# A change to a kernel

A Trainium2 kernel in raw Bass. Each change is traced through the code before it is run; then its result is given, and at the end why.

## The inputs

From the reference program:

~~~python
kernel_name = 'mk_hybrid_d1_jaxref_r4_37da21'
~~~

The reference program's inputs, by name, type and shape:

~~~text
L0_attn_a_x: float32 [2, 2048, 256]
L0_attn_a_Wqkv: float32 [256, 192]
L0_attn_a_Wout: float32 [64, 256]
L0_attn_a_bout: float32 [256]
L0_attn_b_Wq: float32 [256, 256]
L0_attn_b_bq: float32 [256]
L0_attn_b_Wk: float32 [256, 256]
L0_attn_b_bk: float32 [256]
L0_attn_b_Wv: float32 [256, 256]
L0_attn_b_bv: float32 [256]
L0_attn_b_Wo: float32 [256, 256]
L0_attn_b_bo: float32 [256]
L0_ffn_ln_gamma: float32 [256]
L0_ffn_ln_beta: float32 [256]
L0_ffn_abel_w: float32 [256, 256]
L0_ffn_abel_b: float32 [256]
L0_ffn_moe_gate_w: float32 [256, 8]
L0_ffn_moe_gate_b: float32 [8]
L0_ffn_ew1: float32 [8, 256, 512]
L0_ffn_eb1: float32 [8, 512]
L0_ffn_ew2: float32 [8, 512, 256]
L0_ffn_eb2: float32 [8, 256]
L0_ffn_gens: float32 [3, 256, 256]
L0_ffn_gc_w: float32 [512, 1]
L0_ffn_gc_b: float32 [1]
~~~

## The kernel

This version passes the check below. Parts that the changes do not touch are left out, as marked.

~~~python
from contextlib import ExitStack
import concourse.bass as bass
from concourse import mybir
F32, F32R, BF16, I32 = mybir.dt.float32, mybir.dt.float32r, mybir.dt.bfloat16, mybir.dt.int32
ACT, ALU, AX = mybir.ActivationFunctionType, mybir.AluOpType, mybir.AxisListType
P = 128
EPS = 1e-5
BANK = 512
LOWEST = -3.0e38
def build(nc, d, out):
    B, N, C = d["L0_attn_a_x"].shape
    HD = d["L0_attn_a_Wout"].shape[0]
    E, _, H = d["L0_ffn_ew1"].shape
# ... lines 14 to 16 left out
    T = B * N
    NT = T // P
    BT = N // P
    KC = C // P
# ... lines 21 to 31 stand in the diff
        def sb(name, shape, dt=F32):
            return ctx.enter_context(nc.sbuf_tensor(name, shape, dt))
        taken = []
        def sem(name):
            taken.append(nc.alloc_semaphore(name))
            return taken[-1]
        def release(first):
            nc.clear_and_free_semaphores(taken[first:])
            del taken[first:]
            nc.all_engine_barrier()
        def under(name, shape, dt):
            with nc.sbuf_tensor(name, shape, dt) as t:
                return t
# ... lines 45 to 51 stand in the diff
        ab = sb("ab", [P, NT, C])
        ew1 = sb("ew1", [P, KC, E, H])
        queries = under("queries", [P, 2, KC, N], F32)
        ew2 = sb("ew2", [P, HC, E, C])
        abw = sb("abw", [P, KC, C + E])
        gcw = sb("gcw", [P, 2, C])
        gcb = sb("gcb", [P, 1])
        eb1p = sb("eb1p", [2 * QROW + E, H], BF16)
        eb2p = sb("eb2p", [2 * QROW + E, C], BF16)
        abbp = sb("abbp", [2 * QROW + 1, C + E], BF16)
        vbp = sb("vbp", [2 * QROW + 1, C], BF16)
        sel = sb("sel", [2 * QROW + E, E, P], BF16)
# ... lines 64 to 66 left out
        gam = sb("gam", [P, KC])
        ident = sb("ident", [P, P])
        identb = sb("identb", [P, P], BF16)
        causal = sb("causal", [P, P], BF16)
        tri = sb("tri", [P, P], BF16)
        onesb = sb("onesb", [P, P], BF16)
        onesf = sb("onesf", [1, P])
# ... lines 74 to 80 stand in the diff
        ctxm = sb("ctxm", [HD + 1, B, C])
        wout = sb("wout", [HD, C])
        hmask = sb("hmask", [HD, HD])
# ... lines 84 to 90 stand in the diff
        high2 = nc.dram_tensor("high2", (E, P, HC * C), F32).ap()
        xs_out = nc.dram_tensor("residual", (NG, P, GT * C), F32).ap()
        ab_out = nc.dram_tensor("dense", (NG, P, GT * C), F32).ap()
        x_in = sem("x_in")
        class Arena:
            def __init__(self, flat):
                self.flat, self.at = flat, 0
            def take(self, *shape, dt=F32, rows=P):
                n = 1
                for s in shape:
                    n *= s
                w = n if dt in (F32, I32) else (n + 1) // 2
                v = self.flat[0:rows, self.at:self.at + w]
                self.at += w
                assert self.at <= self.flat.shape[1], self.at
                if dt != F32:
                    v = v.bitcast(dt)
                if len(shape) == 2:
                    v = v.rearrange("p (a b) -> p a b", a=shape[0])
                if len(shape) == 3:
                    v = v.rearrange("p (a b c) -> p a b c", a=shape[0], b=shape[1])
                return v
        def flat(t):
            return t[:].rearrange("p a b -> p (a b)")
        wqkv = flat(ab)[:, NT * C - KC * 3 * HD:].rearrange("p (c n) -> p c n", c=KC)
        R = flat(xh)[:, 0:KC * C].rearrange("p (c j) -> p c j", c=KC)
        def cols(view, bc):
            return view.unsqueeze(len(view.shape)).to_broadcast(list(view.shape) + [bc])
        def f32r(view):
            return view.bitcast(F32R)
        def psum(b, n=1):
            return bank[:, b:b + n, :].rearrange("p a b -> p (a b)")
        def copy(eng, o, i, scale=1.0):
            return eng.activation(o, i, ACT.Copy, scale=scale)
        def weights():
# ... lines 126 to 133 left out
            a2 = Arena(w)
# ... lines 135 to 143 left out
            row = a2.take(2, C, rows=1)
            frow = a2.take(C + E, rows=1)
            rem = a2.take(H, rows=E)
            rem2 = a2.take(C, rows=E)
            p2 = a2.take(H, rows=E, dt=BF16)
            gsum = a2.take(NROT * KC)
            gmx, gall = a2.take(1), a2.take(1)
            thr = a2.take(24)
            cmp = a2.take(24)
            sf, scf, scale = a2.take(1), a2.take(1), a2.take(1)
# ... lines 154 to 163 stand in the diff
            g_mx, g_all, A_ok, AT_ps, AT_ok = sem("g_mx"), sem("g_all"), sem("A_ok"), sem("AT_ps"), sem("AT_ok")
            horner_ps, X_ok, s_ok = sem("horner_ps"), sem("X_ok"), sem("s_ok")
            A2_ps, A2_ok, A3_ps, A3_ok, A3T_ps, A3T_ok = (sem("A2_ps"), sem("A2_ok"), sem("A3_ps"), sem("A3_ok"),
                                                          sem("A3T_ps"), sem("A3T_ok"))
            poly_ok, b_ok = sem("poly_ok"), sem("b_ok")
            sq_T, ET_ok, sq_Y = sem("sq_T"), sem("ET_ok"), sem("sq_Y")
            rot_T, rot_TS, rot_Y, rot_ok = sem("rot_T"), sem("rot_TS"), sem("rot_Y"), sem("rot_ok")
            eb2_T, eb2_TS, eb2_Y = sem("eb2_T"), sem("eb2_TS"), sem("eb2_Y")
            at_ps, at_ok, vb_ok = sem("at_ps"), sem("at_ok"), sem("vb_ok")
# ... lines 173 to 177 left out
            with nc.Block() as block:
                @block.sync
                def _(sp):
# ... lines 181 to 194 left out
                    for h in range(2):
                        sp.dma_start(gcw[:, h, :], d["L0_ffn_gc_w"][(1 - h) * C:(2 - h) * C, :].rearrange("n o -> (o n)")
                                     .partition_broadcast(P)).then_inc(w_small, 16)
                    sp.dma_start(gcb[:], d["L0_ffn_gc_b"].partition_broadcast(P)).then_inc(w_small, 16)
                    sp.wait_ge(w_gens, 16)
                    for c in range(KC):
                        sp.dma_start(ew1[:, c, :, :], d["L0_ffn_ew1"][:, c * P:(c + 1) * P, :].rearrange("e p h -> p e h")
                                     ).then_inc(w_ew, 16)
# ... lines 203 to 211 stand in the diff
                    def then(ins):
                        nonlocal n
                        n += 1
                        ins.then_inc(order, 1)
                        pool.wait_ge(order, n)
                    def select(t, pattern, base, cm, op, fill):
                        return pool.affine_select(out=t, in_=t, compare_op=op, fill=fill, base=base, pattern=pattern,
                                                  channel_multiplier=cm)
# ... lines 220 to 226 stand in the diff
                    then(pool.memset(ident[:], 0.0))
                    select(ident[:], [[-1, P]], 0, 1, ALU.not_equal, 1.0).then_inc(consts, 1)
                    then(pool.memset(eye, 0.0))
                    select(eye, [[P, KC], [-1, C]], 0, 1, ALU.not_equal, 1.0).then_inc(consts, 1)
                    then(pool.memset(identb[:], 0.0))
                    select(identb[:], [[-1, P]], 0, 1, ALU.not_equal, 1.0).then_inc(consts, 1)
                    then(pool.memset(zero[:], 0.0))
                    pool.memset(zero[:, C + 1:], -1.0).then_inc(zero_ok, 1)
                    then(pool.memset(tri[:], 1.0))
                    select(tri[:], [[1, P]], 0, -1, ALU.is_gt, 0.0).then_inc(consts, 1)
# ... lines 237 to 251 left out
                    pool.partition_all_reduce(gall, gmx, P, bass.bass_isa.ReduceOp.max).then_inc(g_all, 1)
                @block.vector
                def _(v):
                    n = 0
                    def then(ins):
                        nonlocal n
                        n += 1
                        ins.then_inc(dve, 1)
                        v.wait_ge(dve, n)
                    def parts(o, src, width, rows):
# ... lines 262 to 268 left out
                    v.wait_ge(iotas, 7)
# ... lines 270 to 462 left out
        def after(eng, semaphore, value):
            if not isinstance(value, int) or value >= 1:
                eng.wait_ge(semaphore, value)
        class Norm:
            def __init__(self, name, arena, ring=2):
# ... lines 468 to 474 left out
                self.stats_ok, self.sums_ok = sem(name + "_stats"), sem(name + "_sums")
                self.var_ok, self.arg_ok, self.root_ok = sem(name + "_var"), sem(name + "_arg"), sem(name + "_root")
            def statistics(self, v, n, tiles):
# ... lines 478 to 483 left out
                v.tensor_tensor(dif, st[:, :, 1], st[:, :, 4], ALU.subtract).then_inc(self.sums_ok, 1)
                v.tensor_tensor(m2, st[:, :, 2], st[:, :, 5], ALU.add).then_inc(self.sums_ok, 1)
                v.wait_ge(self.sums_ok, 3 * (n + 1))
                v.scalar_tensor_tensor(dif, dif, 0.25, dif, ALU.mult, ALU.mult).then_inc(self.var_ok, 1)
                v.wait_ge(self.var_ok, 2 * n + 1)
                v.scalar_tensor_tensor(var, m2, 1.0 / C, dif, ALU.mult, ALU.add).then_inc(self.var_ok, 1)
                v.wait_ge(self.var_ok, 2 * n + 2)
                v.tensor_scalar(self.arg[u][:, 0, :], var, EPS, None, ALU.add).then_inc(self.arg_ok, 1)
                v.tensor_scalar(self.arg[u][:, 1, :], var, 1.0 + EPS, EPS * EPS, ALU.mult, ALU.add).then_inc(self.arg_ok, 1)
            def roots(self, pool, n, many=1):
                u = n % self.ring
                at = slice(u * 2 * GT, (u + many) * 2 * GT)
                pool.wait_ge(self.arg_ok, 2 * (n + many))
                pool.tensor_tensor(self.roots_[:, at], self.args[:, at], mhalf[:, 0:1].to_broadcast([P, many * 2 * GT]), ALU.pow).then_inc(self.root_ok, 1)
        qT = work[0:HD + 1, 0:T]
        route = Arena(work[:, WORK - ROUTE:WORK])
        zab = route.take(NT)
# ... lines 501 to 507 stand in the diff
        tails = route.take(E, dt=I32)
        def context():
            a = Arena(flat(ab))
            ln = [a.take(GT, C) for _ in range(2)]
            lnT = [a.take(KC, BANK) for _ in range(2)]
# ... lines 513 to 518 left out
            nb_ok, ln_ok, lnT_ps, lnT_ok = sem("a_nb"), sem("a_ln"), sem("a_lnT_ps"), sem("a_lnT")
            kvq_ps, vq_ok, kmax_ok, ksh_ok = sem("a_kvq_ps"), sem("a_vq"), sem("a_kmax"), sem("a_kshift")
            kexp_ok, ksum_ok, k_ok, ctx_ps = sem("a_kexp"), sem("a_ksum"), sem("a_k"), sem("a_ctx_ps")
            cm_ok, m_ps, ones_ok, m_ok = sem("a_cm"), sem("a_m_ps"), sem("a_ones"), sem("a_m")
# ... lines 523 to 526 left out
            fold_T, fold_TS, fold_Y, fold_ok = sem("fold_T"), sem("fold_TS"), sem("fold_Y"), sem("fold_ok")
# ... lines 528 to 530 left out
            high1_ok, rest1_ok, ew1_ok, rest2_ok = sem("high1"), sem("rest1"), sem("ew1"), sem("rest2")
            st_high = sem("high2_stored")
            st1 = [sem(f"low1_stored{k}") for k in range(2)]
            st2 = [sem(f"low2_stored{k}") for k in range(4)]
# ... lines 535 to 537 left out
            with nc.Block() as block:
                @block.sync
                def _(sp):
                    for n in range(2 * E):
# ... lines 542 to 548 left out
                        if n % 2:
                            sp.dma_start(high2[n // 2].rearrange("p (h c) -> p h c", h=HC), ew2[:, :, n // 2, :]).then_inc(st_high, 16)
# ... lines 551 to 556 left out
                def _(pool):
                    pool.memset(work[HD:HD + 1, 0:T], 1.0).then_inc(ones_ok, 1)
# ... lines 559 to 716 left out
        def mixture(r):
# ... lines 718 to 725 left out
            mine = a.take(2, GT, E)
            eq, cand = mine[:, 0], mine[:, 1]
            cnt = [a.take(GT, E, dt=BF16) for _ in range(2)]
# ... lines 729 to 751 stand in the diff
            if r == 0:
                att_ps, x1_ok = s("att_ps"), s("x1")
            nb_ok, xh_ok, res_ok = s("nb"), s("xh"), s("res")
            xT_ps, xT_ok, ab_ps, gelu_ok, lg_ok = s("xT_ps"), s("xT"), s("dense_ps"), s("gelu"), s("logits")
            dve, cnt_ok, rank_ps, pos_ok, slot_ok, rows_ok = (s("order"), s("cnt"), s("rank_ps"), s("pos"), s("slot"), s("rows"))
# ... lines 757 to 759 left out
            tails_ok, padded, texp_ok, scat = s("tails"), s("padded"), s("texp"), s("scattered")
            x_ld = [s(f"x_loaded{k}") for k in range(RING)]
            y_st, back_ok, zy_ok = s("y_scattered"), s("back"), s("zy")
            xrT_ps, xhigh_ok, xrT_ok, up_ps, hid_ok = s("xrT_ps"), s("xhigh"), s("xrT"), s("up_ps"), s("hid")
            low_ld = s("weights_loaded")
# ... lines 765 to 771 stand in the diff
            sab_ok = s("shut_dense")
            FIRST = 2 * RING - 1
            TURNS = (SLOTS - 1 - FIRST) // RING
            HALF = GT // 2
            assert GT == 4
            TAIL = FIRST + TURNS * RING
# ... lines 778 to 789 stand in the diff
                @block.vector
                def _(v):
                    n = 0
                    def then(ins):
                        nonlocal n
                        n += 1
                        ins.then_inc(dve, 1)
                        v.wait_ge(dve, n)
# ... lines 798 to 805 left out
                    def normalise(g):
# ... lines 807 to 814 left out
                        for t in range(GT):
                            v.tensor_scalar(xh[:, g * GT + t, 0:C], xs[:, g * GT + t, :], nrm.root[q][:, 1, t:t + 1],
                                            nb[u][:, 1, t:t + 1], ALU.mult, ALU.add).then_inc(xh_ok, 1)
# ... lines 818 to 824 left out
                    def choose(g):
# ... lines 826 to 829 left out
                        v.tensor_copy(xh[:, tiles(g), C], token[:, tiles(g)]).then_inc(rows_ok, 1)
                        v.tensor_scalar(xh[:, tiles(g), C + 1], i1, float(E), None, ALU.add).then_inc(rows_ok, 1)
# ... lines 832 to 834 left out
                        v.tensor_tensor(dtop[:, tiles(g)], m2, m1, ALU.subtract).then_inc(d_ok, 1)
# ... lines 836 to 840 left out
                    def locate(g):
                        v.wait_ge(rank_ps, g + 1)
                        pos = lg[g % 2]
                        v.tensor_tensor(pos, ranks,
                                        ebase[:].unsqueeze(1).to_broadcast([P, GT, E]), ALU.add).then_inc(pos_ok, 1)
# ... lines 846 to 849 left out
                    def dense_gate(g):
                        v.wait_ge(gelu_ok, g + 1)
                        for t in range(g * GT, (g + 1) * GT):
                            after(v, zab_ok, t)
                            v.scalar_tensor_tensor(prod, ab[:, t, :], 1.0, gcw[:, 1, :], ALU.mult, ALU.mult,
                                                   accum_out=zab[:, t:t + 1]).then_inc(zab_ok, 1)
# ... lines 856 to 869 left out
                        if 1 <= g < NG - 1:
                            dense_gate(g - 1)
                    v.wait_ge(tot_ps, 1)
# ... lines 873 to 883 stand in the diff
                    then(v.tensor_tensor(cmpt, sx, tincl[:, 0:E - 1].unsqueeze(1).to_broadcast([P, SLOTS, E - 1]), ALU.is_ge))
                    then(v.tensor_reduce(texpf, cmpt, AX.X, ALU.add))
                    v.tensor_copy(texp, texpf).then_inc(texp_ok, 1)
                    then(v.tensor_tensor(weight, cmpt, ntile[:, 0:E - 1].unsqueeze(1).to_broadcast([P, SLOTS, E - 1]), ALU.mult))
# ... lines 888 to 894 stand in the diff
                    v.tensor_copy(trow, row).then_inc(texp_ok, 1)
                    v.tensor_scalar(done, tincl, 1.0, None, ALU.max).then_inc(texp_ok, 1)
                    v.wait_ge(ed_ok, 1)
                    then(v.tensor_scalar(wts[:, :, 0], dtop, 1.0, None, ALU.add))
                    then(v.reciprocal(wts[:, :, 0], wts[:, :, 0]))
                    then(v.tensor_tensor(wts[:, :, 1], dtop, wts[:, :, 0], ALU.mult))
                    def copy_x(j, k, turn):
# ... lines 902 to 931 stand in the diff
                    gate_part(SLOTS - 1, SLOTS - 1)
                    def small(ins):
                        nonlocal n
                        n += 1
                        ins.then_inc(dve, 1)
                    def results(g, t):
                        if 0 <= g < NG:
                            q, i = res[g % RING], g * GT + t
                            v.wait_ge(y2_ok, i + 1)
                            v.scalar_tensor_tensor(q[:, t, 0, 0:C], q[:, t, 0, 0:C], gw2[g % 2][:, t, 0:1], q[:, t, 1, 0:C],
                                                   ALU.mult, ALU.add).then_inc(y1_ok, 1)
                    def whole(g, h):
                        if g >= 0:
# ... lines 945 to 947 left out
                            v.tensor_tensor(o, o, res[g % RING][:, h * HALF:(h + 1) * HALF, 0, 0:C], ALU.add).then_inc(x2_ok, 1)
                    for g in range(NG + 2):
                        u = g % 2
                        if g < NG:
                            v.wait_ge(y_ld[g % RING], 16 * (g // RING + 1))
# ... lines 953 to 971 left out
                            v.tensor_tensor(gw2[u], wts[:, tiles(g), :], cols(gate[u], 2), ALU.mult).then_inc(gate_ok, 1)
                            v.tensor_tensor(shut[u], z[u], gate[u], ALU.mult).then_inc(gate_ok, 1)
# ... lines 974 to 980 left out
                def _(pool):
                    for g in range(4):
                        nrm.roots(pool, g)
                    for h in range(NG):
# ... lines 985 to 987 left out
                        pool.wait_ge(slot_ok, h + 1)
                        for t in range(h * GT, (h + 1) * GT):
                            for k in range(2):
# ... lines 991 to 1012 stand in the diff
                            i = slice(g * GT + h * HALF, g * GT + (h + 1) * HALF)
                            pool.tensor_tensor(xs[:, i, :], xs[:, i, :], ab[:, i, :], ALU.add).then_inc(xab_ok, 1)
                @block.sync
                def _(sp):
# ... lines 1017 to 1021 left out
                    def fetch_weights(e):
# ... lines 1023 to 1025 left out
                        sp.dma_start(low1_in[:, e].rearrange("p c h -> p (c h)"), low1[e]).then_inc(low_ld, 16)
                        sp.dma_start(low2_in[:, e].rearrange("p h c -> p (h c)"), low2[e]).then_inc(low_ld, 16)
                        if r == 1:
                            sp.dma_start(ew2[:, :, e, :], high2[e].rearrange("p (h c) -> p h c", h=HC)).then_inc(low_ld, 16)
                    assert E == NG
                    EARLY = 3
                    for g in range(NG):
# ... lines 1033 to 1042 stand in the diff
                    sp.wait_ge(texp_ok, 3)
                    for g in range(NG):
                        if g < E - 1:
                            sp.wait_ge(dn_ps, sp.value_load(done[0:1, g:g + 1], min_val=1, max_val=SLOTS))
                        else:
                            sp.wait_ge(dn_ps, SLOTS)
# ... lines 1049 to 1055 stand in the diff
                        sp.dma_start(res[g % RING].rearrange("p t k c -> p t (k c)"), y[:, tiles(g), :]).then_inc(y_ld[g % RING], 16)
                    if r == 1:
                        o = out.rearrange("b (n p) c -> p (b n) c", p=P)
                        for g in range(NG):
# ... lines 1060 to 1063 left out
                def _(act):
                    for g in range(NG + 1):
                        if g < NG:
                            act.wait_ge(xT_ps, g + 1)
                            after(act, ab_ps, g - 1)
                            copy(act, xT[g % 2].rearrange("p c n -> p (c n)"), psum(2, 2)).then_inc(xT_ok, 1)
# ... lines 1070 to 1075 left out
                            copy(act, lg[g % 2], logits).then_inc(lg_ok, 1)
                        if g >= 1:
                            act.wait_ge(ab_ps, g)
                            act.activation(ab[:, tiles(g - 1), :].rearrange("p t c -> p (t c)"), psum(4, 2), ACT.Gelu
                                           ).then_inc(gelu_ok, 1)
                    act.wait_ge(d_ok, NG)
# ... lines 1082 to 1104 stand in the diff
                    for g in range(NG + 1):
                        h = g - 1
                        if g >= 1:
                            act.wait_ge(gate_ok, 2 * (h + 1))
                            for t in range(GT):
                                copy(act, res[h % RING][:, t, 1, 0:C], res[h % RING][:, t, 1, 0:C], gw2[h % 2][:, t, 1:2]).then_inc(y2_ok, 1)
# ... lines 1111 to 1113 left out
                        if g >= 1:
                            for t in range(GT):
                                i = h * GT + t
                                copy(act, ab[:, i, :], ab[:, i, :], shut[h % 2][:, t:t + 1]).then_inc(sab_ok, 1)
                @block.tensor
                def _(pe):
# ... lines 1120 to 1137 left out
                    def route(g):
# ... lines 1139 to 1148 left out
                    def rank(g):
# ... lines 1150 to 1154 left out
                        pe.matmul(o, onesb[:], run[g % 2].unsqueeze(1).to_broadcast([P, GT, E]), start=False, stop=False,
                                  skip_group_check=True)
# ... lines 1157 to 1165 left out
                    for g in range(NG + 1):
# ... lines 1167 to 1172 left out
                        if g < NG:
                            route(g)
                        if g >= 1:
                            rank(g - 1)
                        if g == 1:
                            dense(0)
                    pe.wait_ge(run_ok, NG)
# ... lines 1180 to 1225 stand in the diff
                            behind = before is not None
                            ahead = up(j, k, e, [] if is_last(j) else [j + 1])
                            if not is_last(j):
# ... lines 1229 to 1242 stand in the diff
            prob = [w.take(N) for _ in range(2)]
            pw = Arena(work[:, 2 * 2 * BANK:])
            ln = [pw.take(GT, C) for _ in range(2)]
            assert pw.at <= 2 * N
# ... lines 1247 to 1249 left out
            nb_ok, ln_ok, lnT_ps = sem("b_nb"), sem("b_ln"), sem("b_lnT_ps")
            whigh_ok, wlow_ok = sem("b_whigh"), sem("b_wlow")
            khigh_ok, klow_ok, qhigh_ok, vhigh_ok, phigh_ok = (sem("b_khigh"), sem("b_klow"), sem("b_qhigh"), sem("b_vhigh"),
                                                               sem("b_phigh"))
            q_ps, v_ps, q_ok, v_ok = sem("b_q_ps"), sem("b_v_ps"), sem("b_q"), sem("b_v")
            sc_ps, max_ok, exp_ok = sem("b_sc_ps"), sem("b_max"), sem("b_exp")
            pT_ps, pT_ok, pv_ok, inv_ok, x3_ok = sem("b_pT_ps"), sem("b_pT"), sem("b_pv"), sem("b_inv"), sem("b_x3")
            GB = NG // B
            chunks = [(b, i, c) for b in range(B) for i in range(BT) for c in range(i // GT + 1)]
            at = {x: n for n, x in enumerate(chunks)}
# ... lines 1260 to 1262 left out
            def weight(which, part, c, some):
# ... lines 1264 to 1268 left out
            with nc.Block() as block:
# ... lines 1270 to 1274 left out
                def _(v):
                    def normalise(g):
# ... lines 1277 to 1279 left out
                        v.scalar_tensor_tensor(nb[u], nrm.sum[u], -0.5, nrm.root[u][:, 0, :], ALU.mult, ALU.mult).then_inc(nb_ok, 1)
                        v.wait_ge(nb_ok, g + 1)
                        after(v, lnT_ps, g - 1)
                        for t in range(GT):
                            v.tensor_scalar(ln[u][:, t, :], xs[:, g * GT + t, :], nrm.root[u][:, 0, t:t + 1],
                                            nb[u][:, t:t + 1], ALU.mult, ALU.add).then_inc(ln_ok, 1)
                    def low_keys(g):
                        m = slice(g % GB * BANK, (g % GB + 1) * BANK)
                        v.wait_ge(khigh_ok, g + 1)
                        v.tensor_tensor(f32r(keys[:, 1, :, m]), bank[:, 0:2, :], keys[:, 0, :, m], ALU.subtract).then_inc(klow_ok, 1)
                    def low_queries_values(g):
# ... lines 1291 to 1293 left out
                        for c in range(KC):
                            v.scalar_tensor_tensor(f32r(queries[:, 1, c, m]), bank[:, 2 + c, :], qbias[:, c:c + 1], queries[:, 0, c, m],
                                                   ALU.add, ALU.subtract).then_inc(q_ok, 1)
                        v.wait_ge(vhigh_ok, g + 1)
                        ts = slice(l * GT, (l + 1) * GT)
                        v.tensor_tensor(f32r(values[:, 1, ts, :].rearrange("p t c -> p (t c)")), psum(4, 2),
                                        values[:, 0, ts, :].rearrange("p t c -> p (t c)"), ALU.subtract).then_inc(v_ok, 1)
# ... lines 1301 to 1371 left out
                def _(pe):
                    def split(o, left, right, start, stop):
                        for q, (x, y) in enumerate(((0, 0), (0, 1), (1, 0))):
                            last = pe.matmul(o, f32r(left(x)), f32r(right(y)), start=(start and q == 0), stop=(stop and q == 2),
                                             skip_group_check=True)
                        return last
# ... lines 1378 to 1483 left out
~~~

## The check

Each version is built for the chip and then run in the instruction-level simulator with its race detector on. The run must end, and the outputs must be finite and agree with the reference within bounds. A version can fail by a data race, a semaphore race, a deadlock, NaN or inf, wrong values, a read of memory that it has not written, or a refusal by the build. The simulator fills memory that was never written with NaN and refuses most reads of bytes that still belong to an earlier tile.

## Change 1, to the kernel above

~~~diff
--- before.py
+++ after.py
@@ -21,11 +21,13 @@
     HC = H // P
     GT = BANK // P
     NG = NT // GT
-    SLOTS = 2 * T // P + E - 1
-    REGION = T + P
+    TILE = 2 * P
+    SUB = TILE // P
+    SLOTS = 2 * T // TILE + E - 1
+    REGION = T + TILE
     CW = C + 2
     WORK = 7168
-    ROUTE = 669
+    ROUTE = 623
     QROW = 32
     ctx = ExitStack()
     with ctx:
@@ -45,7 +47,7 @@
         low1_in = under("low1_in", [P, E, KC, H], F32)
         xs = sb("xs", [P, NT, C])
         keys = under("keys", [P, 2, KC, N], F32)
-        rows = under("rows", [P, 2, 2, (KC + HC) * P], F32)
+        rows = under("rows", [P, 2 * 2 * (KC + HC) * TILE + 2 * KC * H], F32)
         xh = sb("xh", [P, NT, CW])
         values = under("values", [P, 2, BT, C], F32)
         low2_in = under("low2_in", [P, E, HC, C], F32)
@@ -74,7 +76,7 @@
         mhalf = sb("mhalf", [P, 2 * GT])
         eidx = sb("eidx", [P, E])
         ebase = sb("ebase", [P, E])
-        steps = sb("steps", [P, NT])
+        steps = sb("steps", [P, T // TILE])
         sidx = sb("sidx", [P, SLOTS])
         zero = sb("zero", [P, CW])
         token = sb("token", [P, NT])
@@ -84,7 +86,7 @@
         shares = under("shares", [P, 2, 2, BANK], F32)
         work = sb("work", [P, WORK])
         bank = ctx.enter_context(nc.psum_tensor("bank", [P, 8, BANK], F32))
-        xg = nc.dram_tensor("slots_in", (E * REGION + P, CW), F32).ap()
+        xg = nc.dram_tensor("slots_in", (E * REGION + TILE, CW), F32).ap()
         yg = nc.dram_tensor("results", (2 * T + 2 * P, CW), F32).ap()
         low1 = nc.dram_tensor("low1", (E, P, KC * H), F32).ap()
         low2 = nc.dram_tensor("low2", (E, P, HC * C), F32).ap()
@@ -154,10 +156,10 @@
             sqi = a2.take(1, dt=I32)
             ki = a2.take(24, dt=I32)
             ei, bi = a2.take(E, dt=I32), a2.take(E, dt=I32)
-            ti, ri, zi = a2.take(NT, dt=I32), a2.take(NT, dt=I32), a2.take(1, dt=I32)
+            ti, ri, zi = a2.take(T // TILE, dt=I32), a2.take(NT, dt=I32), a2.take(1, dt=I32)
             ji = a2.take(SLOTS, dt=I32)
             w_small, w_ew, w_gens, w_proj = sem("w_small"), sem("w_ew"), sem("w_gens"), sem("w_proj")
-            zero_ok, zeroed = sem("zero_ok"), sem("blank_tile")
+            zero_ok = sem("zero_ok")
             consts, iotas, order = sem("consts"), sem("iotas"), sem("pool_order")
             bsel_ok, beta_mm, row_ok = sem("bsel_ok"), sem("beta_mm"), sem("row_ok")
             dve = sem("dve_order")
@@ -203,9 +205,6 @@
                     for c in range(HC):
                         sp.dma_start(ew2[:, c, :, :], d["L0_ffn_ew2"][:, c * P:(c + 1) * P, :].rearrange("e p h -> p e h")
                                      ).then_inc(w_ew, 16)
-                    sp.wait_ge(zero_ok, 2)
-                    sp.dma_start(xg[E * REGION:E * REGION + P, :], zero[:]).then_inc(zeroed, 16)
-                    sp.wait_ge(zeroed, 16)
                 @block.gpsimd
                 def _(pool):
                     n = 0
@@ -220,7 +219,7 @@
                     pool.iota(ki, pattern=[[1, 24]], base=127, channel_multiplier=0).then_inc(iotas, 1)
                     pool.iota(ei, pattern=[[1, E]], base=-E, channel_multiplier=0).then_inc(iotas, 1)
                     pool.iota(bi, pattern=[[REGION, E]], base=0, channel_multiplier=0).then_inc(iotas, 1)
-                    pool.iota(ti, pattern=[[P, NT]], base=0, channel_multiplier=0).then_inc(iotas, 1)
+                    pool.iota(ti, pattern=[[TILE, T // TILE]], base=0, channel_multiplier=0).then_inc(iotas, 1)
                     pool.iota(ri, pattern=[[2 * P, NT]], base=0, channel_multiplier=2).then_inc(iotas, 1)
                     pool.iota(zi, pattern=[[0, 1]], base=2 * T, channel_multiplier=2).then_inc(iotas, 1)
                     pool.iota(ji, pattern=[[1, SLOTS]], base=0, channel_multiplier=0).then_inc(iotas, 1)
@@ -501,7 +500,7 @@
         oh = route.take(2 * NT, E, dt=BF16).rearrange("p (k t) e -> p k t e", k=2)
         dtop, wts = route.take(NT), route.take(NT, 2)
         slot = route.take(2, NT, dt=I32)
-        either = route.take(2 * SLOTS)
+        either = route.take(max(2 * SLOTS, C // 2))
         prod = either[:, 0:C // 2].bitcast(BF16)
         texp, trow = (either[:, q * SLOTS:(q + 1) * SLOTS].bitcast(I32) for q in range(2))
         texpf = route.take(SLOTS)
@@ -729,23 +728,26 @@
             run = [a.take(E, dt=BF16) for _ in range(2)]
             lg = [a.take(GT, E) for _ in range(2)]
             rt = Arena(work[:, 0:T])
-            ones, total = rt.take(NT), rt.take(E)
+            ones, total = rt.take(E), rt.take(E)
             done = rt.take(E, dt=I32)
             ntile, tincl, ends = rt.take(E), rt.take(E), rt.take(E)
-            cmpn, cmpt, weight = rt.take(E, NT), rt.take(SLOTS, E - 1), rt.take(SLOTS, E - 1)
+            cmpn, cmpt, weight = rt.take(E, T // TILE), rt.take(SLOTS, E - 1), rt.take(SLOTS, E - 1)
             tf, row, used = rt.take(SLOTS), rt.take(SLOTS), rt.take(SLOTS)
             z, gate, shut = ([rt.take(GT) for _ in range(2)] for _ in range(3))
             zz, gw2 = ([rt.take(GT, 2) for _ in range(2)] for _ in range(2))
             RING = 4
-            x = Arena(flat(xh))
-            x.take(2 * 2 * (KC + HC) * P)
-            xr = [x.take(CW) for _ in range(RING)]
-            xrT = [rows[:, u, :, 0:KC * P] for u in range(2)]
-            hid = [x.take(H) for _ in range(2)]
-            hidT = [rows[:, u, :, KC * P:] for u in range(2)]
-            yr = [x.take(CW) for _ in range(RING)]
-            junk = x.take(C)
-            back = [x.take(1, dt=I32) for _ in range(RING)]
+            parts = Arena(rows[:])
+            xrT = [parts.take(2, KC * TILE) for _ in range(2)]
+            hidT = [parts.take(2, HC * TILE) for _ in range(2)]
+            w1 = parts.take(2, KC * H)
+            x = Arena(flat(xh)[:, parts.at:])
+            back = [x.take(SUB, dt=I32) for _ in range(RING)]
+            free = Arena(work[:, T:WORK - ROUTE])
+            xr = [free.take(SUB, CW) for _ in range(RING)]
+            junk = free.take(C)
+            yr = [rt.take(SUB, CW) for _ in range(RING)]
+            hid = rt.take(HC * TILE)
+            pads = hid[:, 0:SUB * CW].rearrange("p (u c) -> p u c", u=SUB)
             cb = Arena(flat(xh))
             res = [cb.take(GT, 2 * CW).rearrange("p t (k c) -> p t k c", k=2) for _ in range(RING)]
             s = lambda name: sem(f"m{r}_" + name)
@@ -765,7 +767,8 @@
             WEIGHTS = 48 if r == 1 else 32
             spilled = [s(f"spilled{k}") for k in range(4)]
             BACK = 32 * NG // 4
-            hidT_ps, hhigh_ok, hidT_ok, dn_ps, y_ok = s("hidT_ps"), s("hhigh"), s("hidT"), s("down_ps"), s("y")
+            w1_high, w1_low = s("w1_high"), s("w1_low")
+            hhigh_ok, hidT_ok, dn_ps, y_ok = s("hhigh"), s("hidT"), s("down_ps"), s("y")
             y_ld = [s(f"results_loaded{k}") for k in range(RING)]
             z_ok, ez_ok, gate_ok, y2_ok, xab_ok, y1_ok, x2_ok, o_st = (
                 s("z"), s("ez"), s("gate"), s("y2"), s("xab"), s("y1"), s("x2"), s("stored"))
@@ -778,12 +781,16 @@
             ranks = bank[:, 7, 0:GT * E].rearrange("p (t e) -> p t e", t=GT)
             logits = bank[:, 6, 0:GT * E].rearrange("p (t e) -> p t e", t=GT)
             tiles = lambda g: slice(g * GT, (g + 1) * GT)
+            def slots(at):
+                return xg[bass.ds(at, TILE), :].rearrange("(u p) c -> p u c", p=P)
             def over_tiles(eng, step=None, run=None):
                 run = run or (lambda tiles: [step(*t) for t in tiles])
                 run([(j, j % RING, j // RING) for j in range(FIRST)])
                 with eng.Fori(0, TURNS) as i:
                     run([(i * RING + k, k % RING, i + k // RING) for k in range(FIRST, FIRST + RING)])
                 run([(j, j % RING, j // RING) for j in range(TAIL, SLOTS)])
+            def expert(eng, j):
+                return eng.value_load(texp[0:1, j:j + 1] if isinstance(j, int) else texp[0:1, bass.ds(j, 1)], min_val=0, max_val=E - 1)
             def is_last(j):
                 return isinstance(j, int) and j == SLOTS - 1
             with nc.Block() as block:
@@ -873,11 +880,14 @@
                     then(v.tensor_copy(total, bank[:, 6, 0:E]))
                     then(v.tensor_tensor(ends, total, ebase[:], ALU.add))
                     v.tensor_copy(tails, ends).then_inc(tails_ok, 1)
+                    for u in range(SUB):
+                        then(v.tensor_copy(pads[:, u, :], zero[:]))
+                    v.tensor_scalar(pads[:, 1, C:C + 1], zero[:, C:C + 1], -1.0, None, ALU.add).then_inc(tails_ok, 1)
                     for g in range(NG - 2, NG):
                         dense_gate(g)
                     v.wait_ge(zab_ok, NT)
                     then(v.memset(ones, 1.0))
-                    then(v.tensor_tensor(cmpn, cols(total, NT), steps[:].unsqueeze(1).to_broadcast([P, E, NT]), ALU.is_gt))
+                    then(v.tensor_tensor(cmpn, cols(total, T // TILE), steps[:].unsqueeze(1).to_broadcast([P, E, T // TILE]), ALU.is_gt))
                     then(v.tensor_reduce(ntile, cmpn, AX.X, ALU.add))
                     then(v.tensor_tensor_scan(tincl, ones[:, 0:E], ntile, 0.0, ALU.mult, ALU.add))
                     sx = cols(sidx[:], E - 1)
@@ -888,7 +898,7 @@
                     then(v.tensor_reduce(row, weight, AX.X, ALU.add))
                     then(v.tensor_tensor(row, sidx[:], row, ALU.subtract))
                     then(v.tensor_scalar(tf, texpf, float(REGION), float(-E * REGION), ALU.mult, ALU.add))
-                    then(v.scalar_tensor_tensor(row, row, float(P), tf, ALU.mult, ALU.add))
+                    then(v.scalar_tensor_tensor(row, row, float(TILE), tf, ALU.mult, ALU.add))
                     then(v.tensor_scalar(used, sidx[:], tincl[:, E - 1:E], None, ALU.is_lt))
                     then(v.tensor_tensor(row, row, used, ALU.mult))
                     then(v.tensor_scalar(row, row, float(E * REGION), None, ALU.add))
@@ -902,30 +912,39 @@
                         v.wait_ge(xhigh_ok, j + 1)
                         after(v, up_ps, j - 1)
                         q = xrT[k % 2]
-                        v.tensor_tensor(f32r(q[:, 1]), bank[:, k % 2, 0:C], q[:, 0], ALU.subtract).then_inc(xrT_ok, 1)
+                        v.tensor_tensor(f32r(q[:, 1]), bank[:, k % 2, 0:KC * TILE], q[:, 0], ALU.subtract).then_inc(xrT_ok, 1)
+                    def low_weights(j):
+                        e = expert(v, j)
+                        v.wait_ge(low_ld, e * WEIGHTS + WEIGHTS)
+                        after(v, up_ps, j)
+                        v.tensor_copy(f32r(w1[:, 1, :].rearrange("p (o c h) -> p o c h", o=1, c=KC)), low1_in[:, bass.ds(e, 1), :, :]
+                                      ).then_inc(w1_low, 1)
                     def route_back(j, k):
                         b = k % RING
-                        after(v, y_st, 16 * (j - RING + 1))
+                        after(v, y_st, 16 * SUB * (j - RING + 1))
                         e = texpf[:, j:j + 1] if isinstance(j, int) else texpf[:, bass.ds(j, 1)]
-                        v.scalar_tensor_tensor(back[b], xr[b][:, C + 1:], e, xr[b][:, C:C + 1], ALU.not_equal, ALU.add
+                        v.scalar_tensor_tensor(back[b], xr[b][:, :, C + 1], e, xr[b][:, :, C], ALU.not_equal, ALU.add
                                                ).then_inc(back_ok, 1)
                     def gate_part(j, k):
                         v.wait_ge(y_ok, j + 1)
-                        after(v, zy_ok, j)
-                        y = yr[k % RING]
-                        v.scalar_tensor_tensor(junk, y[:, 0:C], 1.0, gcw[:, 0, :], ALU.mult, ALU.mult,
-                                               accum_out=y[:, C:C + 1]).then_inc(zy_ok, 1)
+                        for u in range(SUB):
+                            after(v, zy_ok, SUB * j + u)
+                            y = yr[k % RING][:, u, :]
+                            v.scalar_tensor_tensor(junk, y[:, 0:C], 1.0, gcw[:, 0, :], ALU.mult, ALU.mult,
+                                                   accum_out=y[:, C:C + 1]).then_inc(zy_ok, 1)
                     def step(j, k, turn):
                         if not is_last(j):
+                            low_weights(j + 1)
                             copy_x(j + 1, k + 1, turn)
                         v.wait_ge(hhigh_ok, j + 1)
                         after(v, dn_ps, j - 1)
                         q = hidT[k % 2]
-                        v.tensor_tensor(f32r(q[:, 1]), bank[:, 4 + k % 2, :], q[:, 0], ALU.subtract).then_inc(hidT_ok, 1)
+                        v.tensor_tensor(f32r(q[:, 1]), hid, q[:, 0], ALU.subtract).then_inc(hidT_ok, 1)
                         if not isinstance(j, int) or j >= 1:
                             gate_part(j - 1, k - 1)
                         if not is_last(j):
                             route_back(j + 1, k + 1)
+                    low_weights(0)
                     copy_x(0, 0, 0)
                     route_back(0, 0)
                     over_tiles(v, step)
@@ -991,22 +1010,23 @@
                                 pool.indirect_dma_start(out=xg, out_offset=bass.IndirectOffsetOnAxis(ap=slot[:, k, t:t + 1], axis=0),
                                                         in_=xh[:, t, :], in_offset=None).then_inc(scat, 16)
                     pool.wait_ge(texp_ok, 2)
-                    pool.wait_ge(padded, 16 * E)
+                    pool.wait_ge(padded, 16 * (E + 1))
                     pool.wait_ge(scat, 16 * 2 * NT)
                     def fetch(j):
                         at = pool.value_load(trow[0:1, j:j + 1], min_val=0, max_val=E * REGION)
-                        pool.dma_start(xr[j % RING], xg[bass.ds(at, P), :]).then_inc(x_ld[j % RING], 16)
+                        pool.dma_start(xr[j % RING], slots(at)).then_inc(x_ld[j % RING], 16)
                     for j in range(RING):
                         fetch(j)
                     for j in range(SLOTS):
                         if j + RING < SLOTS:
                             pool.wait_ge(back_ok, j + 1)
                             fetch(j + RING)
-                        pool.wait_ge(zy_ok, j + 1)
+                        pool.wait_ge(zy_ok, SUB * (j + 1))
                         pool.wait_ge(back_ok, j + 1)
-                        after(pool, y_st, 16 * j)
-                        pool.indirect_dma_start(out=yg, out_offset=bass.IndirectOffsetOnAxis(ap=back[j % RING], axis=0),
-                                                in_=yr[j % RING], in_offset=None).then_inc(y_st, 16)
+                        after(pool, y_st, 16 * SUB * j)
+                        for u in range(SUB):
+                            pool.indirect_dma_start(out=yg, out_offset=bass.IndirectOffsetOnAxis(ap=back[j % RING][:, u:u + 1], axis=0),
+                                                    in_=yr[j % RING][:, u, :], in_offset=None).then_inc(y_st, 16)
                     for g in range(NG):
                         for h in range(2):
                             pool.wait_ge(sab_ok, GT * g + HALF * (h + 1))
@@ -1033,10 +1053,11 @@
                         spill(g)
                         if 0 <= g - 3 < EARLY:
                             fetch_weights(g - 3)
-                    sp.wait_ge(tails_ok, 1)
+                    sp.wait_ge(tails_ok, 2)
                     for e in range(E):
                         at = sp.value_load(tails[0:1, e:e + 1], min_val=e * REGION, max_val=e * REGION + T)
-                        sp.dma_start(xg[bass.ds(at, P), :], zero[:]).then_inc(padded, 16)
+                        sp.dma_start(slots(at), pads).then_inc(padded, 16)
+                    sp.dma_start(xg[E * REGION:E * REGION + TILE, :].rearrange("(u p) c -> p u c", p=P), pads).then_inc(padded, 16)
                     sp.wait_ge(x_ld[RING - 1], 16)
                     for e in range(EARLY, E):
                         fetch_weights(e)
@@ -1049,7 +1070,7 @@
                         sp.wait_ge(spilled[g % 4], BACK + 32 * (g // 4))
                         for o, i in ((xs, xs_out), (ab, ab_out)):
                             sp.dma_start(o[:, tiles(g), :].rearrange("p t c -> p (t c)"), i[g]).then_inc(spilled[g % 4], 16)
-                    sp.wait_ge(y_st, 16 * SLOTS)
+                    sp.wait_ge(y_st, 16 * SUB * SLOTS)
                     y = yg[0:2 * T, :].rearrange("(t p k) c -> p t (k c)", p=P, k=2)
                     for g in range(NG):
                         after(sp, x2_ok, 2 * (g - RING + 1))
@@ -1082,23 +1103,32 @@
                     act.activation(dtop, dtop, ACT.Exp).then_inc(ed_ok, 1)
                     def copy_y(j, k, turn):
                         act.wait_ge(dn_ps, j + 1)
-                        after(act, y_st, 16 * (j - RING + 1))
-                        copy(act, yr[k % RING][:, 0:C], bank[:, 6 + k % 2, 0:C]).then_inc(y_ok, 1)
+                        after(act, y_st, 16 * SUB * (j - RING + 1))
+                        copy(act, yr[k % RING][:, :, 0:C], bank[:, 6 + k % 2, :].rearrange("p (u c) -> p u c", u=SUB)).then_inc(y_ok, 1)
                     def high_x(j, k):
                         act.wait_ge(xrT_ps, j + 1)
                         after(act, up_ps, j - 1)
-                        copy(act, f32r(xrT[k % 2][:, 0]), bank[:, k % 2, 0:C]).then_inc(xhigh_ok, 1)
+                        copy(act, f32r(xrT[k % 2][:, 0]), bank[:, k % 2, 0:KC * TILE]).then_inc(xhigh_ok, 1)
+                    def high_weights(j):
+                        e = expert(act, j)
+                        after(act, up_ps, j)
+                        copy(act, f32r(w1[:, 0, :].rearrange("p (c o h) -> p c o h", c=KC, o=1)), ew1[:, :, bass.ds(e, 1), :]
+                             ).then_inc(w1_high, 1)
                     def step(j, k, turn):
+                        if not is_last(j):
+                            high_weights(j + 1)
                         act.wait_ge(up_ps, j + 1)
-                        after(act, hidT_ps, j - 1)
-                        act.activation(hid[k % 2], bank[:, 2 + k % 2, :], ACT.Gelu).then_inc(hid_ok, 1)
+                        after(act, hidT_ok, j)
+                        act.activation(hid, psum(2 + k % 2 * 2, 2), ACT.Gelu).then_inc(hid_ok, 1)
                         if not is_last(j):
                             high_x(j + 1, k + 1)
+                        act.wait_ge(hid_ok, j + 1)
+                        after(act, dn_ps, j - 1)
+                        copy(act, f32r(hidT[k % 2][:, 0]), hid).then_inc(hhigh_ok, 1)
                         if not isinstance(j, int) or j >= 1:
                             copy_y(j - 1, (k - 1) % RING, turn if k >= 1 else turn - 1)
-                        act.wait_ge(hidT_ps, j + 1)
-                        after(act, dn_ps, j - 1)
-                        copy(act, f32r(hidT[k % 2][:, 0]), bank[:, 4 + k % 2, :]).then_inc(hhigh_ok, 1)
+                    act.wait_ge(texp_ok, 1)
+                    high_weights(0)
                     high_x(0, 0)
                     over_tiles(act, step)
                     copy_y(SLOTS - 1, (SLOTS - 1) % RING, (SLOTS - 1) // RING)
@@ -1180,46 +1210,52 @@
                     pe.wait_ge(lg_ok, NG)
                     pe.matmul(bank[:, 6, 0:E], onesb[:], run[NG % 2], start=True, stop=True).then_inc(tot_ps, 1)
                     pe.wait_ge(texp_ok, 1)
-                    def expert(j):
-                        return pe.value_load(texp[0:1, j:j + 1] if isinstance(j, int) else texp[0:1, bass.ds(j, 1)],
-                                             min_val=0, max_val=E - 1)
-                    def split(o, rows, chunks, high, low):
-                        for c in range(chunks):
-                            hi, lo = (f32r(rows[:, q, c * P:(c + 1) * P]) for q in range(2))
-                            pe.matmul(o, hi, f32r(high(c)), start=(c == 0), stop=False)
-                            pe.matmul(o, hi, f32r(low(c)), start=False, stop=False)
-                            pe.matmul(o, lo, f32r(high(c)), start=False, stop=False)
+                    def split(o, left, right, first):
+                        for q, (x, y) in enumerate(((0, 0), (0, 1), (1, 0))):
+                            pe.matmul(o, f32r(left(x)), f32r(right(y)), start=(first and q == 0), stop=False, skip_group_check=True)
                     def turn_x(j, k, turn):
                         pe.wait_ge(x_ld[k % RING], turn * 16 + 16)
                         after(pe, xrT_ok, j - 1)
                         for c in range(KC):
-                            last = pe.transpose(bank[:, k % 2, c * P:(c + 1) * P], xr[k % RING][:, c * P:(c + 1) * P], ident[:])
+                            for u in range(SUB):
+                                last = pe.transpose(bank[:, k % 2, c * TILE + u * P:c * TILE + (u + 1) * P],
+                                                    xr[k % RING][:, u, c * P:(c + 1) * P], ident[:])
                         last.then_inc(xrT_ps, 1)
                     def up(j, k, e, load):
                         pe.wait_ge(low_ld, e * WEIGHTS + WEIGHTS)
+                        pe.wait_ge(w1_high, j + 1)
+                        pe.wait_ge(w1_low, j + 1)
                         pe.wait_ge(xrT_ok, j + 1)
                         after(pe, hid_ok, j - 1)
-                        o = bank[:, 2 + k % 2, :]
-                        split(o, xrT[k % 2], KC, lambda c: ew1[:, c, bass.ds(e, 1), :], lambda c: low1_in[:, bass.ds(e, 1), c, :])
-                        loaded = [expert(t) for t in load]
-                        pe.matmul(o, sel[:, bass.ds(e, 1), :], eb1p[:], start=False, stop=True).then_inc(up_ps, 1)
+                        own = bass.ds(e, 1)
+                        for m in range(HC):
+                            h = slice(m * P, (m + 1) * P)
+                            o = bank[:, 2 + k % 2 * 2 + m * TILE // BANK, m * TILE % BANK:m * TILE % BANK + TILE]
+                            for c in range(KC):
+                                split(o, lambda x: w1[:, x, c * H + m * P:c * H + (m + 1) * P],
+                                      lambda y: xrT[k % 2][:, y, c * TILE:(c + 1) * TILE], c == 0)
+                            if m == HC - 1:
+                                loaded = [expert(pe, t) for t in load]
+                            last = pe.matmul(o, eb1p[:, h], sel[:, own, 0:1].to_broadcast([2 * QROW + E, 1, TILE]), start=False, stop=True,
+                                             skip_group_check=True)
+                        last.then_inc(up_ps, 1)
                         return loaded
-                    def turn_h(j, k):
-                        pe.wait_ge(hid_ok, j + 1)
-                        after(pe, hidT_ok, j - 1)
-                        for c in range(HC):
-                            last = pe.transpose(bank[:, 4 + k % 2, c * P:(c + 1) * P], hid[k % 2][:, c * P:(c + 1) * P], ident[:])
-                        last.then_inc(hidT_ps, 1)
                     def down(j, k, e):
                         pe.wait_ge(hidT_ok, j + 1)
                         after(pe, y_ok, j - 1)
-                        o = bank[:, 6 + k % 2, 0:C]
-                        split(o, hidT[k % 2], HC, lambda c: ew2[:, c, bass.ds(e, 1), :], lambda c: low2_in[:, bass.ds(e, 1), c, :])
-                        pe.matmul(o, sel[:, bass.ds(e, 1), :], eb2p[:], start=False, stop=True).then_inc(dn_ps, 1)
+                        own = bass.ds(e, 1)
+                        for u in range(SUB):
+                            o = bank[:, 6 + k % 2, u * C:(u + 1) * C]
+                            for m in range(HC):
+                                at = m * TILE + u * P
+                                split(o, lambda x: hidT[k % 2][:, x, at:at + P],
+                                      lambda y: low2_in[:, own, m, :] if y else ew2[:, m, own, :], m == 0)
+                            last = pe.matmul(o, sel[:, own, :], eb2p[:], start=False, stop=True, skip_group_check=True)
+                        last.then_inc(dn_ps, 1)
                     kept = [pe.alloc_register(f"m{r}_expert{q}") for q in range(2)]
                     def run_tiles(run):
                         if isinstance(run[0][0], int) and run[0][0] == 0:
-                            e, before = expert(0), None
+                            e, before = expert(pe, 0), None
                         else:
                             e, before = (pe.snap(q, min_val=0, max_val=E - 1) for q in kept)
                         for j, k, turn in run:
@@ -1229,14 +1265,13 @@
                                 turn_x(j + 1, k + 1, turn + (k + 1) // RING)
                             if behind:
                                 down(j - 1, k - 1, before)
-                            turn_h(j, k)
                             before, e = e, ahead[0] if ahead else None
                         if e is not None:
                             pe.reg_mov(kept[0], e)
                             pe.reg_mov(kept[1], before)
                     turn_x(0, 0, 0)
                     over_tiles(pe, run=run_tiles)
-                    down(SLOTS - 1, SLOTS - 1, expert(SLOTS - 1))
+                    down(SLOTS - 1, SLOTS - 1, expert(pe, SLOTS - 1))
         def attention():
             w = Arena(work[:])
             w.take(2 * 2 * BANK)
~~~

### Trace

1. The hunks in order.
 - Constants: TILE=256, SUB=2, and new SLOTS, REGION and ROUTE.
 - `rows` becomes one flat [P, n] view under `xh`.
 - `steps` and `ti` take T//TILE columns; `xg` grows.
 - The blank-tile DMA and `zeroed` go.
 - `either` gets a floor of C//2.
 - Mixture arenas: `xrT`, `hidT` and `w1` in `rows`; `back` after them; `xr` and `junk` in work[T:]; `yr`, `hid` and `pads` in work[0:T].
 - Semaphores: `w1_high` and `w1_low` come in, `hidT_ps` goes. Helpers `slots` and `expert` are added.
 - Vector: pads, `low_weights`, two-part gate. Pool: two scatters per tile. Sync: pads DMAs plus a blank tile.
 - Scalar: `high_weights`, Gelu over two banks, copy of `hid`. Tensor: `up` yields transposed hidden rows, `turn_h` goes.

2. Sizes. `psum(2, 2)` feeding xT gives KC=2, C=256. The old `hid` [H] in one 512-column bank gives H=512, HC=4. The old ROUTE of 669 fits E=NG=8, T=4096, NT=32, SLOTS=71: 32+256+32+64+64+142+71+8=669. The new SLOTS is 32+7=39, and the sum is 32+256+32+64+64+128+39+8=623, the new constant.

3. Does `rows` fit? 4·6·256=6144, plus 2·2·512=2048, gives 8192 words. `xh` is 32·258=8256 words. `parts` takes 2048+4096+2048=8192, exactly. `back` takes 8 of the 64 words that remain.

4. Work arenas. `rt`: 48 + 128 + 273 + 273 + 117 + 24 + 32 = 895, `yr` 2064 makes 2959, `hid` 1024 makes 3983, below 4096. `free`: 7168-623-4096=2449 words; `xr` 2064 plus `junk` 256 is 2320. Both fit. `ones` has 8 columns and is read as `ones[:, 0:E]`.

5. Are pad destinations unique? Column C of `zero` starts at 2T+2p (`zi`), and column C+1 is -1, so `not_equal` adds 1. Pad u=0 goes to 2T+2p+1. Pad u=1 carries 2T+2p-1 and goes to 2T+2p. Any 128-row window holds pad indices that map to distinct odd or even rows, and the two scatters of one tile also differ. Tiles are separated by `after(pool, y_st, 16 * SUB * j)`. The highest row is 2T+255, inside 2T+256.

6. Padding bounds and order. The tail is at most e·REGION+T, plus 256 reaches the region's end. `sp.wait_ge(tails_ok, 2)` takes both vector increments, and the pad copies before the second used `then`. Pool waits 16·(E+1)=144 on `padded`, which matches 8+1 DMAs. `hid` shares bytes with `pads`; the first Gelu follows up_ps, x_ld and therefore `padded`, so that reuse is ordered.

7. PSUM by hand. Tile 0 uses bank 0 for the transposes (2·2·128=512 columns), banks 2 and 3 for `up`, and bank 6 for `down`. Tile 1 uses 1, 4-5 and 7. In `up`, m=0,1 fill bank 2 and m=2,3 bank 3. Group m=1 starts after m=0 ended in that bank, so clearing the written bits harms nothing. Reuse for tile 2 waits `hid_ok` 1. No conflict.

8. Can the ring of waits lock? Tensor up(1) needs `w1_high` 2, from scalar step 0, which waits `up_ps` 1, given by up(0). It needs `w1_low` 2 and `xrT_ok` 2 from vector step 0, whose high half needs turn_x(1), issued after up(0). down(0) needs `hidT_ok` 1, from hid of tile 0. Middle trips repeat this with j. At j=38 no load is made and the final down(38) follows. Waits of 2(j+1) on `zy_ok` and 32·39 on `y_st` agree with the increments. Nothing locks.

9. Are `hid` and `w1` reused safely inside the loop? Gelu j waits `hidT_ok` j, after the vector read, and the scalar copy of the earlier tile precedes it. `high_weights(j + 1)` waits `up_ps` j+1, so up(j) has finished reading `w1`. In the steady loop both hold.

10. What orders the very first write of `w1`? The scalar prologue is `act.wait_ge(texp_ok, 1)`, `high_weights(0)`. Inside it, `after(act, up_ps, j)` with j=0 emits no wait. The copy then writes `w1[:, 0, :]`, words 6144 to 7167 of `rows`, which are the same bytes as `xh`. Words 6144..7167 of `xh` are tiles 23 (23·258=5934) to 27 (27·258=6966). `w1[:, 1, :]`, words 7168 to 8191, covers tiles 27 to 31.

11. Who still reads those tiles? Pool scatters `in_=xh[:, t, :]` into `xg`, two DMAs per tile, each incrementing `scat`. Their completion is awaited only by `pool.wait_ge(scat, 16 * 2 * NT)` before the fetches. `texp_ok` is incremented by the vector engine after its own chain (tot_ps, zab_ok, cmpt, texpf). The printed lines of that chain do not wait on `scat`. `slot_ok` lets pool begin a scatter; it says nothing of its end. So at `texp_ok` 1 the scatters of tiles 24 to 31 may be queued or in flight.

12. Is there another edge? In the kernel before, the first write to this area was `high_x(0, 0)` behind `xrT_ps`, hence `x_ld`, hence `scat`. The new copy stands before `high_x(0, 0)`, so that edge arrives too late. `d_ok` and `gelu_ok` concern logits and the dense branch. The DMA page of the Trainium skill (DMA: Bandwidth & Descriptors) says that only the full completion count of the DMA gives an order, and scalar observes none here.

13. The vector side: `low_weights(0)` waits `low_ld` for the expert of slot 0. For expert 0 to 2 these loads are issued in the early sync loop, before `x_ld`, so `scat` is not implied either. Its write touches tiles 27 to 31, the last to be scattered. That is a second instance. If the writes do overtake, token rows in `xg` get weights in place of activations.

14. Remaining places. `xr` overlays the front arena, but its fetch waits `texp_ok` 2 and `scat`, behind all of dense_gate. The vector `value_load` of `texp` follows later waited `then` instructions on the same queue; no printed line waits for `texp_ok` there, a lesser doubt. Omitted lines 846 to 869 might hold some wait, but one covering the final group's scatters is not shown.

15. Weighing. Space, counts, pads and the steady loop hold. The unordered pair, `high_weights(0)` writing `w1` against the scatter DMAs reading `xh` tiles 23 to 27, exists on every schedule, since no semaphore path links them. A race detector is expected to report it in the first mixture, before any value is compared.

Verdict before the run: it fails with a data race (chance of passing: 13 in 100).

### Result

The version read memory that it had not written, or went out of bounds.

~~~text
RuntimeError: Attempt to read data for sbuf tensor xh (id: 10) accessed memory that's potentially conflicting with
  - rows (line 45, 
~~~

## Trying a fix

Steps 10 to 13 found it. The message, cut after `rows (line 45,`, fits a scatter reading `xh` where `w1`, a view of `rows`, was already written. Both prologue writes need the full `scat` count. Step 14's vector read of `texp` gets `texp_ok` too.

~~~diff
--- before.py
+++ after.py
@@ -945,4 +945,6 @@
                         if not is_last(j):
                             route_back(j + 1, k + 1)
+                    v.wait_ge(texp_ok, 3)
+                    v.wait_ge(scat, 16 * 2 * NT)
                     low_weights(0)
                     copy_x(0, 0, 0)
@@ -1129,4 +1131,5 @@
                             copy_y(j - 1, (k - 1) % RING, turn if k >= 1 else turn - 1)
                     act.wait_ge(texp_ok, 1)
+                    act.wait_ge(scat, 16 * 2 * NT)
                     high_weights(0)
                     high_x(0, 0)
~~~

Both first writes of `w1` now follow all 64 scatters, a count of 1024 that Pool already awaits. No cycle arises: `high_x(0, 0)` and `copy_x(0, 0, 0)` depended on `scat` through `x_ld` anyway. No space changes. The remaining risk is a hidden fault: column C+1 of `yr`, now in `work`, is scattered without being written by the tile loop, and may be NaN if nothing earlier filled it. A pass is more likely than not. Chance of passing: 68 in 100.

The patched version read memory that it had not written, or went out of bounds.

~~~text
RuntimeError: Attempt to read data for sbuf tensor work (id: 46) accessed memory that's partially uninitialized
~~~

### A second try, on top of the first

The conflict between `xh` and `rows` is gone; another fault that it hid now shows. The message names `work`, partially uninitialized. Change 1 moved `yr` there through `rt.take(SUB, CW)`. `copy_y` writes columns 0 to C-1 and the `accum_out` of `gate_part` writes column C, while the scatter reads all CW = C+2 columns of `yr[j % RING][:, u, :]`. Nothing in the tile loop writes column C+1. The former `yr` lay in `xh`, whose normalised rows had filled those words; in `work`, `qT` covers only HD+1 partitions, so the column likely stays unwritten on others. The message gives no address, but `pads` is filled by full-width copies and `xr` by full-width loads. The column needs one write per ring buffer, in the vector prologue: nothing overwrites it later, and `zy_ok` orders the scatter behind it.

~~~diff
--- before.py
+++ after.py
@@ -947,4 +947,6 @@
                     v.wait_ge(texp_ok, 3)
                     v.wait_ge(scat, 16 * 2 * NT)
+                    for b in range(RING):
+                        then(v.memset(yr[b][:, :, C + 1], 0.0))
                     low_weights(0)
                     copy_x(0, 0, 0)
~~~

Four memsets, each with its own `then`, fill the two missing words per partition of every `yr` buffer before any scatter. They share no byte with the columns that scalar writes, and Pool waits for later vector increments of `zy_ok`. The order count rises by four on both sides, and no space changes. What remains is a fault later in the tile loop or in the second mixture that neither run has reached; a pass is likely. Chance of passing: 77 in 100.

The patched version passed the check.

The first run shows the conflict over `xh` gone, the second that filling column C+1 suffices; the patched version was not run on a chip. The missing order behind the scatters is cured. The memsets answer the check's rule on unwritten memory: the earlier `yr` sent leftover words of `xh` in column C+1 and passed, and beyond the load into `res` no printed line reads that column of the results, so on the printed lines the outputs do not rest on it. The `texp_ok` wait is not proven necessary. That earlier code left this column partly unfilled was a guess at left-out lines. Given up is any overlap of the first `w1` copies with unfinished scatters.

## Why change 1 failed

The ownership rule in the check's text is what reported the first fault. Before the change, Pool's own fetches into `xr` made the first writes over `xh`, behind its `scat` wait. The DMA page's completion rule means a chip could scatter weights as token rows; not run. Under the check's rule on unwritten memory, a DMA that sends a whole row needs every column written, unused ones included.

The trace in hindsight. Steps 10 to 13 reached the cause. Step 12 has one detail wrong: before the change `high_x(0, 0)` wrote words 0 to 255 of `rows`, not the area of `w1`, and Pool's fetches into `xr` had already written over `xh`, behind the `scat` wait; the missing edge is the same. Step 15 went wrong in its last sentence, "A race detector is expected to report it": the run ended instead in a refused read, since `rows` and `xh` are two named tensors over the same bytes.

No step asked who writes column C+1 of `yr`; step 4 checked only its space. Step 15's "Space, counts, pads and the steady loop hold" was therefore too wide, since the scatters in Pool's loop sent that column partly unwritten. The run of the first try stopped on a partially uninitialized read of `work`, and the patched version, which fills that column, passed. The wait for step 14's doubt about the vector `value_load` of `texp` came in together with the `scat` waits.

To carry over. When a new buffer is laid over bytes that queued DMAs still read, check that its first write is ordered behind those DMAs' full count, directly or through another wait; in a prologue `after(..., 0)` emits nothing. If the overlay joins two named tensors, weigh the simulator's ownership refusal beside the race report, and recheck every column of a moved buffer that a DMA sends whole.
